# A change to a kernel

A Trainium2 kernel in raw Bass. Each change is traced through the code before it is run; then its result is given, and at the end why.

## The inputs

From the reference program:

~~~python
kernel_name = 'mk_gnn_resnorm_d4_gnn_r32_c1c59d'
~~~

The reference program's inputs, by name, type and shape:

~~~text
x: float32 [3125, 64]
src: int32 [53125]
dst: int32 [53125]
edge_weight: float32 [53125]
edge_weight1: float32 [53125, 1]
node_vec1: float32 [3125, 1]
L0_gnn_W1: float32 [64, 64]
L0_gnn_b1: float32 [64]
L0_gnn_W2: float32 [64, 64]
L0_gnn_b2: float32 [64]
L1_gnn_eW1: float32 [129, 128]
L1_gnn_eb1: float32 [128]
L1_gnn_eW2: float32 [128, 128]
L1_gnn_eb2: float32 [128]
L1_gnn_nW1: float32 [192, 128]
L1_gnn_nb1: float32 [128]
L1_gnn_nW2: float32 [128, 64]
L1_gnn_nb2: float32 [64]
L2_gnn_W1: float32 [64, 1]
L2_gnn_W2: float32 [64, 1]
L2_gnn_W3: float32 [64, 64]
L2_gnn_W4: float32 [64, 192]
L3_gnn_W: float32 [11, 64, 64]
L3_gnn_bias: float32 [64]
~~~

## The kernel

This version passes the check below. Parts that the changes do not touch are left out, as marked.

~~~python
import math
import numpy as np
import concourse.bass as bass
from concourse import mybir
from contextlib import ExitStack, contextmanager
F32, BF16, I32 = mybir.dt.float32, mybir.dt.bfloat16, mybir.dt.int32
ALU = mybir.AluOpType
ACT = mybir.ActivationFunctionType
X = mybir.AxisListType.X
P = 128
V, E, D, H = 3125, 53125, 64, 128
NB = 25
B = V // NB
CH = E // B
W = 18
WIN = P * W
CAP = P
NC = NB + 1
NT = NB * NC
MW = 3128
KMAX = 10
# ... lines 22 to 26 left out
class Steps:
    def __init__(self, eng, sem):
        self.eng, self.sem, self.base, self.n = eng, sem, 0, 0
# ... lines 30 to 33 left out
    def wait(self):
        self.eng.wait_ge(self.sem, self.base + self.n)
def in_pairs(eng, count, body, last=0):
# ... lines 37 to 45 left out
def place_edges(nc, a, c, t):
    with ExitStack() as s:
        sb = lambda n, sh, d: s.enter_context(nc.sbuf_tensor(n, sh, d))
        sem = lambda n: s.enter_context(nc.semaphore(n))
# ... lines 50 to 67 left out
        def load_windows(eng, to, pairs, lo, hi, done):
            with eng.Fori(lo, hi) as b:
                b = b.with_bounds(min_val=lo, max_val=hi - 1)
                first = eng.value_load(start_i[0:1, bass.ds(b, 1)], min_val=0, max_val=E - WIN)
# ... lines 72 to 257 left out
        stage = sb("stage", [P, 2, W], F32)
# ... lines 259 to 333 left out
def edge_tables(nc, c, t, slots, rows_d):
    with ExitStack() as s:
        sb = lambda n, sh, d: s.enter_context(nc.sbuf_tensor(n, sh, d))
        sem = lambda n: s.enter_context(nc.semaphore(n))
        minus = sb("minus", [P, NT], F32)
        row_sb = sb("row_sb", [B, NC, P], BF16)
        ps = [s.enter_context(nc.psum_tensor(f"ps_row{i}", [P, 8, P], BF16)) for i in range(4)]
# ... lines 341 to 377 left out
def l0_inputs(nc, ctx, t):
    sb = lambda n, sh, d: ctx.enter_context(nc.sbuf_tensor(f"L0_{n}", sh, d))
    sem = lambda n: ctx.enter_context(nc.semaphore(f"L0_{n}"))
    l = Bag()
    l.W1, l.W2, l.b1, l.b2 = sb("W1", [D, D], F32), sb("W2", [D, D], F32), sb("b1", [D, 1], F32), sb("b2", [B, D], F32)
    l.groups = [range(g, min(g + 6, NB)) for g in range(0, NB, 6)]
# ... lines 384 to 391 left out
    sb = lambda n, sh, d: ctx.enter_context(nc.sbuf_tensor(f"L1_{n}", sh, d))
# ... lines 393 to 409 left out
def count_matrices(nc, a, c, t, m2_d, l0):
    with ExitStack() as s:
        sb = lambda n, sh, d: s.enter_context(nc.sbuf_tensor(n, sh, d))
        sem = lambda n: s.enter_context(nc.semaphore(n))
        pb = lambda n: s.enter_context(nc.psum_tensor(n, [P, 512], F32))
        POOL = [2, 6]
        DVE = [g for g in range(len(GROUPS)) if g not in POOL]
# ... lines 417 to 420 left out
        stage = [sb(f"codes{i}", [P, NC, 2], F32) for i in range(2)]
# ... lines 422 to 425 left out
        stored = [sem("panel0_stored"), sem("panel1_stored")]
        turn = sb("pool_turn", [P, len(POOL)], F32)
        padded, staged, turns, dve_ready, pool_ready, counted, moved, added, wdone = map(sem, (
            "padded", "codes_staged", "pool_turns", "dve_onehots_ready", "pool_onehots_ready", "counted",
            "blocks_moved", "extras_added", "w_summed"))
        src1 = t.src1[:].rearrange("p (c b) -> p c b", b=NB)
        dst1 = t.dst1[:].rearrange("p (c b) -> p c b", b=NB)
        wparts = t.wparts[:].rearrange("p (c b) k -> p c b k", b=NB)
        with nc.Block() as block:
            @block.gpsimd
            def _(pool):
# ... lines 437 to 440 left out
                pool.sem_inc(pool_ready, 1)
# ... lines 442 to 455 left out
            def _(dve):
                dve.wait_ge(padded, 1)
                dve.sem_inc(added, 1)
# ... lines 459 to 503 left out
            def _(pe):
                pe.sem_inc(counted, 2)
# ... lines 506 to 532 left out
            def _(act):
                act.wait_ge(padded, 1)
                def body(b, k):
                    for g, tiles in enumerate(GROUPS):
                        bank, n = (k * NG + g) % 2, min(len(tiles), NB - tiles[0])
                        act.wait_ge(counted, NG * b + g + 3)
                        if g == 0 and not (isinstance(b, int) and b == 0):
                            act.wait_ge(stored[k], 8 * (b - k) + 16)
# ... lines 541 to 545 left out
            def _(sp):
# ... lines 547 to 550 left out
                sp.dma_start(t.xb[:], a["x"].rearrange("(b p) d -> p b d", p=B)).then_inc(l0.x_in, 16)
                for g in range(2):
                    load_xT(sp, a, l0, g)
                for k in range(2):
                    sp.sem_inc(stored[k], 16)
                def body(b, k):
                    sp.wait_ge(added, b + 2)
                    sp.dma_start(m2_d[bass.ds(b, 1)].rearrange("o p n -> p (o n)"), panel[k][:]).then_inc(stored[k], 16)
                in_pairs(sp, NB, body)
                sp.wait_ge(stored[0], 16 * ((NB + 1) // 2) + 16)
                sp.wait_ge(stored[1], 16 * (NB // 2) + 16)
def spread(pe, nc, mat, ob, parts, ps):
    for kb in range(NB):
        last = nc.tensor.matmul(ps[:, 0:3 * D], mat[0:B, kb, ob * B:ob * B + P],
                                parts[:, kb].rearrange("p r d -> p (r d)"), start=(kb == 0), stop=(kb == NB - 1))
    return last
def split(nc, S, parts, src, rest):
    S(nc.vector.tensor_copy(parts(0), src))
    S.wait()
    S(nc.vector.tensor_tensor(rest, src, parts(0), ALU.subtract))
    S.wait()
    S(nc.vector.tensor_copy(parts(1), rest))
    S.wait()
# ... lines 574 to 577 left out
def normalize(nc, dve, S, y, stats, mv, std, rstd, out, var_ready, std_ready, counted=0, known=0, chunks=1,
              chunk_done=None):
    S.wait()
    for b in range(counted, NB):
        S(nc.vector.bn_stats(stats[:, b, :], y[:, b, :]))
    S.wait()
    for b in range(known, NB):
        last = nc.vector.bn_aggr(mv[:, b, :], stats[:, b, :])
    last.then_inc(var_ready, 1)
    dve.wait_ge(var_ready, 1)
    S(nc.vector.tensor_tensor(y[:], y[:], mv[:, :, 0:1].broadcast_to([B, NB, D]), ALU.subtract))
    dve.wait_ge(std_ready, 1)
    S(nc.vector.reciprocal(rstd[:], std[:]))
    S.wait()
    for blocks in halves(chunks):
        last = nc.vector.tensor_tensor(out[:, blocks], y[:, blocks], rstd[:, blocks].unsqueeze(2).broadcast_to(
            [B, blocks.stop - blocks.start, D]), ALU.mult)
# ... lines 595 to 597 left out
def roots(nc, act, c, mv, std, var_ready, std_ready):
    act.wait_ge(var_ready, 1)
    nc.scalar.activation(std[:], mv[:, :, 1], ACT.Sqrt, bias=c.eps[0:B, :]).then_inc(std_ready, 1)
# ... lines 601 to 603 left out
def gcn_layers(nc, a, c, t, l0, l1):
    with ExitStack() as s:
        sb = lambda n, sh, d: s.enter_context(nc.sbuf_tensor(f"L0_{n}", sh, d))
        sem = lambda n: s.enter_context(nc.semaphore(f"L0_{n}"))
        pb = lambda n: s.enter_context(nc.psum_tensor(f"L0_{n}", [P, 512], F32))
        parts = [sb(f"gparts{i}", [B, NB, 3, D], BF16) for i in range(2)]
        xT, W1, W2, b1, b2, groups = l0.xT, l0.W1, l0.W2, l0.b1, l0.b2, l0.groups
# ... lines 611 to 615 left out
        psA, psT, psZ = ([pb(f"{n}{i}") for i in range(2)] for n in ("psA", "psT", "psZ"))
        h_ready, parts_ready, sums, summed, turned, relued, z_ready, step, xb, y2, var, root = map(
            sem, ("h_ready", "parts_ready", "sums_ready", "sum_kept",
                  "turned", "hidden_ready", "z_ready", "gcn_step", "x_bias", "rows_done", "var_ready", "std_ready"))
        y = t.xa
        with nc.Block() as block:
# ... lines 622 to 628 left out
            def _(pe):
                pe.wait_ge(small_in, 64)
                for g, blocks in enumerate(groups):
                    pe.wait_ge(xT_in[g % 2], 16 * (g // 2 + 1))
                    if g >= 2:
                        pe.wait_ge(parts_ready, g - 1)
# ... lines 635 to 639 left out
                pe.wait_ge(parts_ready, len(groups))
                def turn(b):
# ... lines 642 to 644 left out
                    nc.tensor.transpose(psT[b % 2][0:D, 0:B], sumr[b % 2][:], c.ident[0:B, 0:B]).then_inc(turned, 1)
                def times_w2(b):
                    pe.wait_ge(relued, b + 1)
                    if b >= 2:
                        pe.wait_ge(parts_ready, len(groups) + b - 1)
                    nc.tensor.matmul(psZ[b % 2][0:B, 0:D], hT[b % 2][:], W2[:], start=True, stop=True
                                     ).then_inc(z_ready, 1)
                for b in range(NB):
                    if b >= 2:
                        pe.wait_ge(summed, b - 1)
                    spread(pe, nc, t.mat, b, parts[0], psA[b % 2]).then_inc(sums, 1)
# ... lines 656 to 662 left out
                pe.wait_ge(parts_ready, len(groups) + NB)
                for b in range(NB):
                    if b >= 2:
                        pe.wait_ge(y2, b - 1)
                    spread(pe, nc, t.mat, b, parts[1], psA[b % 2]).then_inc(sums, 1)
            @block.scalar
            def _(act):
                act.wait_ge(small_in, 64)
                for b in range(NB):
                    act.wait_ge(turned, b + 1)
                    if b >= 2:
                        act.wait_ge(z_ready, b - 1)
                    nc.scalar.activation(hT[b % 2][:], psT[b % 2][0:D, 0:B], ACT.Relu, bias=b1[:]).then_inc(relued, 1)
                roots(nc, act, c, mv, std, var, root)
            @block.vector
            def _(dve):
                S = Steps(dve, step)
                def hidden_parts(b):
                    dve.wait_ge(z_ready, b + 1)
                    dve.wait_ge(parts_ready, len(groups) + b)
                    split(nc, S, lambda r: parts[1][:, b, r, :], psZ[b % 2][0:B, 0:D], rest[:, 0, :]
                          ).then_inc(parts_ready, 1)
                dve.wait_ge(small_in, 64)
                dve.wait_ge(x_in, 16)
                nc.vector.tensor_tensor(t.xb[:], t.xb[:], b2[:].unsqueeze(1).broadcast_to([B, NB, D]), ALU.add
                                        ).then_inc(xb, 1)
                for g, blocks in enumerate(groups):
                    n, b = len(blocks), blocks[0]
                    src = psZ[g % 2][0:B, 0:n * D].rearrange("p (b d) -> p b d", d=D)
                    dve.wait_ge(h_ready, g + 1)
                    if g:
                        dve.wait_ge(parts_ready, g)
                    split(nc, S, lambda r: parts[0][:, b:b + n, r, :], src, rest[:, 0:n, :]).then_inc(parts_ready, 1)
                for b in range(NB):
                    dve.wait_ge(sums, b + 1)
                    if b >= 2:
                        dve.wait_ge(turned, b - 1)
                    nc.vector.reduce_sum(sumr[b % 2][:], psA[b % 2][0:B, 0:3 * D].rearrange("p (r d) -> p d r", r=3),
                                         X).then_inc(summed, 1)
# ... lines 702 to 705 left out
                dve.wait_ge(xb, 1)
                for b in range(NB):
                    k = b % 2
                    dve.wait_ge(sums, NB + b + 1)
                    if b == 0:
                        S.wait()
# ... lines 712 to 715 left out
                    S.wait()
                    nc.vector.tensor_tensor(y[:, b, :], sumr[k][:], t.xb[:, b, :], ALU.add).then_inc(y2, 1)
# ... lines 718 to 722 left out
                normalize(nc, dve, S, y, bn, mv, std, rstd, t.xb, var, root, NB - 1, NB - 2
                          ).then_inc(xb, 1)
def edge_network(nc, a, c, t, rows_d, m2_d, w, l2):
    HOT = NC * P
    with ExitStack() as s:
        sb = lambda n, sh, d: s.enter_context(nc.sbuf_tensor(f"L1_{n}", sh, d))
        sem = lambda n: s.enter_context(nc.semaphore(f"L1_{n}"))
        pb = lambda n: s.enter_context(nc.psum_tensor(f"L1_{n}", [P, 512], F32))
# ... lines 731 to 762 left out
        turned, x1t_ready, q_ps, q_cast, q_cut, q_done, prep, wd_set, q_tail = map(sem, (
            "x1_turned", "x1T_ready", "q_ready", "q_cast", "q_cut", "q_split", "prep_step", "wd_parts", "q_tail"))
        rows_in = [sem("rows0_in"), sem("rows1_in")]
        rows = rows_d.rearrange("(f c b r) -> f c b r", f=5, c=NC, r=P)
        one = lambda ap: ap.rearrange("o n -> (o n)")
        def load_rows(sp, b, k):
            for buf, f in ((srow, 0), (drow, 1)):
# ... lines 770 to 772 left out
                sp.dma_start(buf[k][0:B, NB * P:HOT],
                             one(rows[f, NB, bass.ds(b, 1)]).partition_broadcast(B)).then_inc(rows_in[k], 16)
# ... lines 775 to 784 left out
        with nc.Block() as block:
            @block.sync
            def _(sp):
# ... lines 788 to 790 left out
                sp.dma_start(q[B:P], wd3[B:P].unsqueeze(1).broadcast_to([3, NB, 3, H])).then_inc(q_tail, 16)
# ... lines 792 to 796 left out
            def _(pe):
                for g, blocks in enumerate(tile_groups):
# ... lines 799 to 803 left out
                    last.then_inc(turned, 1)
# ... lines 805 to 814 left out
            def _(act):
                for g, blocks in enumerate(tile_groups):
                    act.wait_ge(turned, g + 1)
# ... lines 818 to 821 left out
                for g in range(len(tile_groups) + 1):
                    if g < len(tile_groups):
                        act.wait_ge(q_ps, g + 1)
                        nc.scalar.copy(q_part(g, 0), q_sum(g)).then_inc(q_cast, 1)
                    if g >= 1:
                        act.wait_ge(q_cut, g)
                        nc.scalar.copy(q_part(g - 1, 1), q_rest(g - 1)).then_inc(q_cast, 1)
            @block.vector
            def _(dve):
# ... lines 831 to 833 left out
                dve.wait_ge(turned, len(tile_groups))
                S(nc.vector.tensor_tensor(t.xb[:], t.xb[:], nb2[:].unsqueeze(1).broadcast_to([B, NB, D]), ALU.add))
                dve.wait_ge(wd_set, 1)
                for g in range(len(tile_groups) + 1):
                    if g < len(tile_groups):
# ... lines 839 to 841 left out
                        nc.vector.tensor_tensor(q_rest(g), q_sum(g), q_part(g, 0), ALU.subtract).then_inc(q_cut, 1)
# ... lines 843 to 846 left out
        (panels_in, rows_hot, staged, pre_done, e1_ready, z2_done, biased, silu2_done, cut, e2_ready,
         hot_ready, seg_done, agg_ready, n1_ready, z1_ready, out_ready, out_kept, stats, xs_ready, p_ps, p_ready, var,
         root, step) = map(sem, (
# ... lines 850 to 853 left out
        first = lambda b: isinstance(b, int) and b == 0
# ... lines 855 to 859 left out
        with nc.Block() as block:
# ... lines 861 to 869 left out
            def _(pool):
                def panel(i):
                    pool.wait_ge(pre_done, NG * i + 1)
                    pool.wait_ge(xs_ready, 1)
                    pool.dma_start(t.mat[0:B, bass.ds(i, 1), :].rearrange("p o n -> p (o n)"),
                                   m2_d[bass.ds(i, 1)].rearrange("o p n -> p (o n)")).then_inc(panels_in, 16)
                def cuts(b, k):
                    for g, tiles in enumerate(GROUPS):
# ... lines 878 to 882 left out
                        nc.gpsimd.tensor_tensor(over[bank][:, 0:n], e, high(e), ALU.subtract).then_inc(cut, 1)
# ... lines 884 to 890 left out
            def _(pe):
# ... lines 892 to 959 left out
                for count in (pre_done, n1_ready, out_ready):
                    pe.sem_inc(count, 1)
# ... lines 962 to 971 left out
            def _(act):
                def stage_x(b, k):
                    nc.scalar.copy(xs[k][:], x1T[:, bass.ds(b * B, B)]).then_inc(xs_ready, 1)
# ... lines 975 to 985 left out
                def keep_agg(b, k):
                    act.wait_ge(seg_done, NG * b + NG)
                    act.wait_ge(n1_ready, b + 1)
                    nc.scalar.copy(aggs[k][:], ps_agg[k][:, 0:B]).then_inc(agg_ready, 1)
# ... lines 990 to 1007 left out
                act.sem_inc(agg_ready, 1)
# ... lines 1009 to 1016 left out
            def _(dve):
                S = Steps(dve, step)
                def split_p(b, k):
# ... lines 1020 to 1023 left out
                    dve.wait_ge(step, 3 * b)
                    v = nc.vector
                    v.tensor_copy(pp[k][:, 0, :], ps_p[0:B, 0:H]).then_inc(step, 1)
                    dve.wait_ge(step, 3 * b + 1)
                    v.tensor_tensor(rest[0:B, 0:H], ps_p[0:B, 0:H], pp[k][:, 0, :], ALU.subtract).then_inc(step, 1)
                    dve.wait_ge(step, 3 * b + 2)
                    v.tensor_copy(pp[k][:, 1, :], rest[0:B, 0:H]).then_inc(step, 1)
                    dve.wait_ge(step, 3 * b + 3)
                    v.tensor_tensor(pp[k][:, 2, :], rest[0:B, 0:H], pp[k][:, 1, :], ALU.subtract).then_inc(p_ready, 1)
# ... lines 1033 to 1042 left out
                def rows_to_hot(b, k):
# ... lines 1044 to 1046 left out
                    nc.vector.tensor_copy(codes[k][:, NB:NC], t.src1[:, bass.ds(b + NB * NB, 1)]).then_inc(staged, 1)
# ... lines 1048 to 1096 left out
                for count in (hot_ready, out_kept):
                    dve.sem_inc(count, 1)
# ... lines 1099 to 1114 left out
    sb = lambda n, sh, d: ctx.enter_context(nc.sbuf_tensor(f"L2_{n}", sh, d))
# ... lines 1116 to 1127 left out
def message_layer(nc, a, c, t, m2_d, l2):
    with ExitStack() as s:
        sb = lambda n, sh, d: s.enter_context(nc.sbuf_tensor(f"L2_{n}", sh, d))
        sem = lambda n: s.enter_context(nc.semaphore(f"L2_{n}"))
        pb = lambda n: s.enter_context(nc.psum_tensor(f"L2_{n}", [P, 512], F32))
# ... lines 1133 to 1144 left out
        psT, psM, psZ = ([pb(f"{n}{i}") for i in range(2)] for n in ("psT", "psM", "psZ"))
        psG = pb("psG")
        (nv_in, tail_in, turned, x2t, hmu_ps, hmut, z_ps, parts_ready, nv_set, w_set, g_ps, g_set, sums,
         kept, var, root, step) = map(sem, (
# ... lines 1149 to 1151 left out
        groups = [range(g, min(g + 4, NB)) for g in range(0, NB, 4)]
        cols = lambda g: slice(groups[g][0] * B, (groups[g][-1] + 1) * B)
        z_of = lambda g: psZ[g % 2][0:B, 0:len(groups[g]) * 2 * D].rearrange("p (b d) -> p b d", d=2 * D)
        with nc.Block() as block:
# ... lines 1156 to 1159 left out
            def _(pool):
                pool.wait_ge(nv_in, 16)
                for g in range(len(groups)):
                    nv = feat[D:D + 2, cols(g)]
                    nc.gpsimd.tensor_scalar(nv, nv, c.sign[D:D + 2, :], 0.0, ALU.mult, ALU.max).then_inc(nv_set, 1)
            @block.scalar
            def _(act):
                for b in range(HEAD, NB):
                    act.dma_start(t.mat[0:B, b, :], m2_d[b]).then_inc(tail_in, 16)
                def keep_columns(g):
                    n = len(groups[g])
                    act.wait_ge(turned, g + 1)
                    if g >= 2:
                        act.wait_ge(hmu_ps, g - 1)
                    nc.scalar.copy(x2T[g % 2][:, 0:n * B].rearrange("p (b n) -> p b n", n=B),
                                   psT[g % 2][0:D, 0:n * P].rearrange("p (b n) -> p b n", n=P)[:, :, 0:B]
                                   ).then_inc(x2t, 1)
                keep_columns(0)
                for g, blocks in enumerate(groups):
                    if g + 1 < len(groups):
# ... lines 1180 to 1183 left out
                roots(nc, act, c, mv, std, var, root)
            @block.tensor
            def _(pe):
                def turn(g):
                    if g >= 2:
                        pe.wait_ge(x2t, g - 1)
                    for i, b in enumerate(groups[g]):
                        last = nc.tensor.transpose(psT[g % 2][0:D, i * P:i * P + B], t.xb[:, b, :], c.ident[0:B, 0:B])
                    last.then_inc(turned, 1)
# ... lines 1193 to 1200 left out
                def hidden(g):
                    n = len(groups[g])
# ... lines 1203 to 1210 left out
                for g, blocks in enumerate(groups):
                    k, n = g % 2, len(blocks)
                    if g + 2 < len(groups):
                        turn(g + 2)
                    if g + 1 < len(groups):
                        hidden(g + 1)
                    if g >= 2:
                        pe.wait_ge(parts_ready, g - 1)
# ... lines 1219 to 1226 left out
                pe.wait_ge(parts_ready, len(groups))
                for b in range(NB):
                    if b >= 2:
                        pe.wait_ge(kept, b - 1)
                    spread(pe, nc, t.mat, b, parts, psT[b % 2]).then_inc(sums, 1)
            @block.vector
            def _(dve):
                S = Steps(dve, step)
# ... lines 1235 to 1237 left out
                S(v.tensor_copy(mix[0:D, D:2 * D], c.ident[0:D, 0:D]))
                S(v.tensor_scalar(w1pm[:, D:D + 1], w1c[:], 0.0, None, ALU.max))
                S(v.tensor_scalar(w1pm[:, D + 1:D + 2], w1c[:], -1.0, 0.0, ALU.mult, ALU.max))
                S(v.tensor_scalar(w2pm[:, 0, :], c.ones[0:D, 0:B], w2c[:], 0.0, ALU.mult, ALU.max))
                S(v.tensor_scalar(w2pm[:, 1, :], c.ones[0:D, 0:B], w2c[:], -1.0, ALU.mult, ALU.mult))
                S(v.tensor_scalar(mix[D:D + 2, D:2 * D], mix[D:D + 2, D:2 * D], c.sign[D:D + 2, :], 0.0, ALU.mult,
                                  ALU.max))
                S(v.reduce_sum(we[:], t.wsum[:, :, 0:6].rearrange("p b (s r) -> p b s r", r=3), X))
                S.wait()
                v.tensor_scalar(w2pm[:, 1, :], w2pm[:, 1, :], 0.0, None, ALU.max).then_inc(w_set, 1)
                dve.wait_ge(g_ps, 1)
                v.tensor_copy(ge[:].rearrange("p s d -> p (s d)"), psG[0:B, 0:2 * D])
                v.tensor_copy(mix[D:D + 2, 0:D], psG[D:D + 2, 128:128 + D]).then_inc(g_set, 1)
                for g, blocks in enumerate(groups):
                    n, b = len(blocks), blocks[0]
                    dve.wait_ge(z_ps, g + 1)
                    S(v.tensor_copy(base[:, b:b + n, :], z_of(g)[:, :, D:2 * D]))
                    if g:
                        dve.wait_ge(parts_ready, g)
                    split(nc, S, lambda r: parts[:, b:b + n, r, :], z_of(g)[:, :, 0:D], rest[:, 0:n, :]
                          ).then_inc(parts_ready, 1)
                dve.wait_ge(parts_ready, len(groups))
                for b in range(NB):
                    r = sumr[b % 2][:]
                    dve.wait_ge(sums, b + 1)
                    if b >= 1:
                        dve.wait_ge(kept, b)
                    S(v.reduce_sum(r, psT[b % 2][0:B, 0:3 * D].rearrange("p (r d) -> p d r", r=3), X))
                    S.wait()
                    for i in range(2):
                        S(v.scalar_tensor_tensor(r, ge[:, i, :], we[:, b, i:i + 1], r, ALU.mult, ALU.add))
                        S.wait()
                    S(v.scalar_tensor_tensor(r, r, 0.0, base[:, b, :], ALU.max, ALU.add))
                    S.wait()
                    v.scalar_tensor_tensor(t.xa[:, b, :], r, 0.0, t.xb[:, b, :], ALU.max, ALU.add).then_inc(kept, 1)
                    if b >= 1:
                        S(v.bn_stats(bn[:, b - 1, :], t.xa[:, b - 1, :]))
                    if b >= 2:
                        S(v.bn_aggr(mv[:, b - 2, :], bn[:, b - 2, :]))
                dve.wait_ge(kept, NB)
                normalize(nc, dve, S, t.xa, bn, mv, std, rstd, t.xb, var, root, NB - 1, NB - 2)
def polynomial_layer(nc, a, c, t, out):
    with ExitStack() as s:
        sb = lambda n, sh, d: s.enter_context(nc.sbuf_tensor(f"L3_{n}", sh, d))
        sem = lambda n: s.enter_context(nc.semaphore(f"L3_{n}"))
        pb = lambda n: s.enter_context(nc.psum_tensor(f"L3_{n}", [P, 512], F32))
# ... lines 1284 to 1305 stand in the diff
                sp.dma_start(Wk[:], a["L3_gnn_W"].rearrange("k i o -> i k o")).then_inc(w_in, 16)
                sp.dma_start(bias[:], a["L3_gnn_bias"].partition_broadcast(B)).then_inc(w_in, 16)
                rows = out.rearrange("(b p) d -> p b d", p=B)
                for i, blocks in enumerate(halves(2)):
                    sp.wait_ge(written, i + 1)
                    sp.dma_start(rows[:, blocks], t.xb[:, blocks]).then_inc(stored, 16)
                sp.wait_ge(stored, 32)
            @block.scalar
            def _(act):
                scale_weights = lambda k: nc.scalar.mul(Wk[:, k, :], Wk[:, k, :], 1.0 / math.factorial(k))
                act.wait_ge(deg_set, 1)
                nc.scalar.activation(root_deg[:], safe[:], ACT.Sqrt).then_inc(droot, 1)
                for g, blocks in enumerate(groups):
                    n = len(blocks)
                    if g == 2:
                        act.wait_ge(w_in, 32)
                        scale_weights(KMAX).then_inc(wk_set, 1)
                    act.wait_ge(turned, g + 1)
                    nc.scalar.copy(x3T[:, 4 * g * B:(4 * g + n) * B].rearrange("p (b n) -> p b n", n=B),
                                   psT[g % 2][0:D, 0:n * P].rearrange("p (b n) -> p b n", n=P)[:, :, 0:B]
                                   ).then_inc(x3t, 1)
# ... lines 1327 to 1341 stand in the diff
                def turn(g):
# ... lines 1343 to 1350 stand in the diff
                for g, blocks in enumerate(groups):
                    if g + 2 < len(groups):
                        turn(g + 2)
                    pe.wait_ge(x3t, g + 1)
                    if g >= 2:
                        pe.wait_ge(parts_ready, 4 * (g - 1))
                    for i, b in enumerate(blocks):
                        last = nc.tensor.matmul(psY[g % 2][0:B, i * D:(i + 1) * D], x3T[:, b * B:(b + 1) * B],
# ... lines 1359 to 1372 stand in the diff
                            last = nc.tensor.matmul(ps[:, 0:3 * D], t.mat[0:B, kb, b * B:b * B + P],
                                                    parts[src][:, kb].rearrange("p r d -> p (r d)"),
                                                    start=(kb == 0), stop=(kb == NB - 1))
# ... lines 1376 to 1381 stand in the diff
            def _(dve):
# ... lines 1383 to 1429 stand in the diff
                        v.tensor_tensor(p(2), e, p(1), ALU.subtract).then_inc(parts_ready, 1)
                    assert S.n == NB * PER
                with dve.Fori(0, KMAX, 2) as it:
                    it = it.with_bounds(min_val=0, max_val=KMAX - 2)
                    term(it, 0)
# ... lines 1435 to 1440 stand in the diff
def cleared_semaphores(nc, prefix, *names):
    sems = [nc.alloc_semaphore(name=f"{prefix}_{n}") for n in names]
    yield sems
    nc.clear_and_free_semaphores(sems)
    nc.all_engine_barrier()
def edge_sums(nc, name, g, table, pick, node, acc):
    C = D + 3
    with ExitStack() as s:
        sb = lambda n, sh, d: s.enter_context(nc.sbuf_tensor(f"{name}_{n}", sh, d))
        pick_i, node_f, rows = sb("pick_i", [B, 1], I32), sb("node_f", [B, 1], F32), sb("rows", [B, C], F32)
        ps = s.enter_context(nc.psum_tensor(f"{name}_ps", [P, 4, 512], F32))
        turn = sb("turn", [B, 1], F32)
        cleared, staged, turns, gathered, hot_ready, product, added = s.enter_context(cleared_semaphores(
            nc, name, "cleared", "staged", "turns", "gathered", "onehot_ready", "product", "added"))
        banks = [range(lo, min(lo + 7, NB)) for lo in range(0, NB, 7)]
        with nc.Block() as block:
            @block.vector
            def _(dve):
                nc.vector.memset(acc[:], 0.0).then_inc(cleared, 1)
                dve.wait_ge(cleared, 1)
                for count in (added, turns):
                    dve.sem_inc(count, 1)
                with dve.Fori(0, CH) as it:
                    dve.wait_ge(added, it + 1)
                    dve.wait_ge(turns, it + 1)
                    nc.vector.tensor_copy(pick_i[:], pick[:, bass.ds(it, 1)])
                    nc.vector.tensor_copy(node_f[:], node[:, bass.ds(it, 1)])
                    nc.vector.tensor_copy(rows[:, D:C], g.own[:, bass.ds(it, 1), :].rearrange("p o k -> p (o k)")
                                          ).then_inc(staged, 1)
                    dve.wait_ge(staged, it + 1)
                    nc.vector.tensor_scalar(g.hot[:], g.nodes[:], node_f[:], None, ALU.is_equal
                                            ).then_inc(hot_ready, 1)
                    dve.wait_ge(product, it + 1)
                    for k, blocks in enumerate(banks):
                        n, v = len(blocks), acc[:, blocks[0]:blocks[-1] + 1, :]
                        last = nc.vector.tensor_tensor(
                            v, v, ps[0:B, k, 0:n * C].rearrange("p (b c) -> p b c", c=C), ALU.add)
                    last.then_inc(added, 1)
            @block.gpsimd
            def _(pool):
                with pool.Fori(0, CH) as it:
                    pool.wait_ge(staged, it + 1)
                    nc.gpsimd.tensor_tensor(turn[:], g.ident[0:B, 0:1], g.ident[0:B, 0:1], ALU.add
# ... lines 1484 to 1488 left out
            def _(pe):
                with pe.Fori(0, CH) as it:
                    pe.wait_ge(gathered, 16 * it + 16)
                    pe.wait_ge(hot_ready, it + 1)
                    for k, blocks in enumerate(banks):
                        for i, b in enumerate(blocks):
                            last = nc.tensor.matmul(ps[0:B, k, i * C:(i + 1) * C], g.hot[:, b * B:(b + 1) * B],
                                                    rows[:], start=True, stop=True)
                    last.then_inc(product, 1)
def edge_network_sums(nc, g, p_table, q_table, wd, eb1, eb2, eW2, acc):
    with ExitStack() as s:
        sb = lambda n, sh, d: s.enter_context(nc.sbuf_tensor(f"EN_{n}", sh, d))
# ... lines 1501 to 1504 left out
        ps = s.enter_context(nc.psum_tensor("EN_ps", [P, 4, 512], F32))
# ... lines 1506 to 1508 left out
        (cleared, staged, turns, gathered, summed, h1_ready, turned, h1t_ready, z_ps, z2_ready, h2_ready, hot_ready,
# ... lines 1510 to 1513 left out
        with nc.Block() as block:
            @block.vector
            def _(dve):
                nc.vector.memset(acc[:], 0.0).then_inc(cleared, 1)
                dve.wait_ge(cleared, 1)
                for count in (added, turns):
                    dve.sem_inc(count, 1)
                with dve.Fori(0, CH) as it:
                    dve.wait_ge(added, 2 * it + 1)
                    dve.wait_ge(turns, it + 1)
                    nc.vector.tensor_copy(src_i[:], g.src_i[:, bass.ds(it, 1)])
                    nc.vector.tensor_copy(dst_i[:], g.dst_i[:, bass.ds(it, 1)])
                    nc.vector.tensor_copy(src_f[:], g.src_f[:, bass.ds(it, 1)])
                    nc.vector.tensor_copy(w1[:], g.w1[:, bass.ds(it, 1)]).then_inc(staged, 1)
# ... lines 1528 to 1532 left out
                    nc.vector.scalar_tensor_tensor(pre[:], wd[:], w1[:], pre[:], ALU.mult, ALU.add
# ... lines 1534 to 1538 left out
                    for half in range(2):
                        dve.wait_ge(product, 2 * it + half + 1)
                        for k, blocks in enumerate(banks):
                            n, v = len(blocks), acc[:, blocks[0]:blocks[-1] + 1, half * D:(half + 1) * D]
                            last = nc.vector.tensor_tensor(
                                v, v, ps[0:B, k, 0:n * D].rearrange("p (b c) -> p b c", c=D), ALU.add)
                        last.then_inc(added, 1)
            @block.gpsimd
            def _(pool):
                with pool.Fori(0, CH) as it:
                    pool.wait_ge(staged, it + 1)
                    nc.gpsimd.tensor_tensor(turn[:], g.ident[0:B, 0:1], g.ident[0:B, 0:1], ALU.add
# ... lines 1551 to 1558 left out
            def _(act):
                with act.Fori(0, CH) as it:
                    act.wait_ge(summed, 3 * it + 3)
                    nc.scalar.activation(h1[:], pre[:], ACT.Silu).then_inc(h1_ready, 1)
                    act.wait_ge(turned, it + 1)
                    nc.scalar.copy(h1T[:], ps_t[:, 0:B]).then_inc(h1t_ready, 1)
# ... lines 1565 to 1567 left out
            def _(pe):
                with pe.Fori(0, CH) as it:
                    pe.wait_ge(h1_ready, it + 1)
                    nc.tensor.transpose(ps_t[:, 0:B], h1[:], g.ident[0:B, 0:B]).then_inc(turned, 1)
# ... lines 1572 to 1583 left out
def node_product(nc, name, g, terms, out, bias):
    with ExitStack() as s:
# ... lines 1586 to 1591 left out
        ps = s.enter_context(nc.psum_tensor(f"{name}_ps", [P, 512], F32))
        staged, turned, rows_t, product, kept = s.enter_context(cleared_semaphores(
            nc, name, "staged", "turned", "rowsT_ready", "product", "kept"))
        with nc.Block() as block:
            @block.vector
            def _(dve):
                dve.sem_inc(kept, 1)
# ... lines 1599 to 1608 left out
            def _(pe):
                with pe.Fori(0, NB) as b:
# ... lines 1611 to 1614 left out
                    last.then_inc(turned, 1)
# ... lines 1616 to 1621 left out
            def _(act):
                with act.Fori(0, NB) as b:
                    act.wait_ge(turned, b + 1)
# ... lines 1625 to 1627 left out
def store_rows(nc, name, table, rows):
    with cleared_semaphores(nc, name, "stored") as (stored,), nc.Block() as block:
        @block.sync
        def _(sp):
            sp.dma_start(table.rearrange("(b p) d -> p b d", p=B), rows).then_inc(stored, 16)
            sp.wait_ge(stored, 16)
def add_and_normalize(nc, name, c, g, x, y):
    with ExitStack() as s:
        step, var, root = s.enter_context(cleared_semaphores(nc, name, "norm_step", "var_ready", "std_ready"))
        with nc.Block() as block:
            @block.vector
            def _(dve):
                S = Steps(dve, step)
                S(nc.vector.tensor_tensor(y[:], y[:], x[:], ALU.add))
                normalize(nc, dve, S, y, g.bn, g.mv, g.std, g.rstd, x, var, root).then_inc(root, 1)
# ... lines 1643 to 1645 left out
def any_order(nc, a, c, x, y, out):
    with ExitStack() as s:
        sb = lambda n, sh, d: s.enter_context(nc.sbuf_tensor(f"any_{n}", sh, d))
# ... lines 1649 to 1654 left out
        g.ident = c.ident
# ... lines 1656 to 1659 left out
        nothing = sb("nothing", [B, H], F32)
# ... lines 1661 to 1713 left out
                    v.tensor_scalar(tb("Wk")[:, k, :], tb("Wk")[:, k, :], inv, None, ALU.mult)
# ... lines 1715 to 1740 left out
        with cleared_semaphores(nc, "any_L2_step", "step") as (step,), nc.Block() as block:
            @block.vector
            def _(dve):
# ... lines 1744 to 1748 left out
                S.wait()
# ... lines 1750 to 1753 left out
        with cleared_semaphores(nc, "any_he_step", "step") as (step,), nc.Block() as block:
            @block.vector
            def _(dve):
# ... lines 1757 to 1760 left out
                S.wait()
                v.tensor_tensor(he, he, side, ALU.add)
        node_product(nc, "any_L2e", g, [(z, tb("W4b")[:])], y, nothing[:, 0:D])
        some, dinv = sb("some", [B, NB], F32), sb("dinv", [B, NB], F32)
        root_deg = sb("root_deg", [B, NB], F32)
        with cleared_semaphores(nc, "any_msg", "step", "root") as (step, droot), nc.Block() as block:
            @block.vector
            def _(dve):
# ... lines 1769 to 1773 left out
                S.wait()
                S(v.scalar_tensor_tensor(y[:], y[:], 0.0, hx[:], ALU.max, ALU.add))
                S.wait()
                S(v.tensor_tensor(y[:], y[:], hmu[:], ALU.add))
                S.wait()
                S(v.tensor_scalar(y[:], y[:], 0.0, None, ALU.max))
                dve.wait_ge(droot, 1)
                S(v.reciprocal(dinv[:], root_deg[:]))
                S.wait()
                v.tensor_tensor(dinv[:], dinv[:], some[:], ALU.mult)
            @block.scalar
            def _(act):
                act.wait_ge(step, 1)
                nc.scalar.activation(root_deg[:], dinv[:], ACT.Sqrt).then_inc(droot, 1)
# ... lines 1788 to 1790 left out
        for k in range(KMAX - 1, -1, -1):
# ... lines 1792 to 1798 left out
            with cleared_semaphores(nc, f"any_term{k}", "step") as (step,), nc.Block() as block:
                @block.vector
                def _(dve):
# ... lines 1802 to 1804 left out
                    S.wait()
# ... lines 1806 to 1816 left out
        sb = lambda n, sh, d: ctx.enter_context(nc.sbuf_tensor(n, sh, d))
# ... lines 1818 to 1821 left out
        c.ident, c.ident_bf = sb("ident", [P, P], F32), sb("ident_bf", [P, P], BF16)
        c.placed_i = sb("placed_i", [1, 1], I32)
        c.eps = sb("eps", [P, 1], F32)
        t.src1 = sb("src1", [P, NT], F32)
# ... lines 1826 to 1828 left out
        t.xa, t.xb = sb("xa", [B, NB, D], F32), sb("xb", [B, NB, D], F32)
# ... lines 1830 to 1856 left out
def kernel(**inputs):
# ... lines 1858 to 1860 left out
    src, dst = np.asarray(inputs["src"]), np.asarray(inputs["dst"])
# ... lines 1862 to 1876 left out
~~~

## The check

Each version is built for the chip and then run in the instruction-level simulator with its race detector on. The run must end, and the outputs must be finite and agree with the reference within bounds. A version can fail by a data race, a semaphore race, a deadlock, NaN or inf, wrong values, a read of memory that it has not written, or a refusal by the build. The simulator fills memory that was never written with NaN and refuses most reads of bytes that still belong to an earlier tile.

## Change 1, to the kernel above

~~~diff
--- before.py
+++ after.py
@@ -1284,22 +1284,28 @@
         parts = [sb(f"parts{i}", [B, NB, 3, D], BF16) for i in range(2)]
         x3T = sb("x3T", [D, V], F32)
         Wk, bias, w_in = sb("Wk", [D, KMAX + 1, D], F32), sb("bias", [B, D], F32), sem("weights_in")
-        wk = [sb(f"wk{i}", [D, D], F32) for i in range(2)]
-        some, root_deg, dinv = sb("some", [B, NB], F32), sb("root_deg", [B, NB], F32), sb("dinv", [B, NB], F32)
-        safe = sb("safe", [B, NB], F32)
+        some, root_deg, scale = sb("some", [B, NB], F32), sb("root_deg", [B, NB], F32), sb("scale", [B, NB], F32)
+        wk = sb("wk", [D, 2 * D], F32)
+        safe, scale2 = sb("safe", [B, NB], F32), sb("scale2", [B, NB], F32)
         sumr, diff, rest = ([sb(f"{n}{i}", [B, D], F32) for i in range(2)] for n in ("sumr", "diff", "rest"))
         old = lambda lo, hi: t.src1[0:B, lo * NB:hi * NB].rearrange("p (b s) -> p b s", s=hi - lo)
         bn, mv = old(0, 6), old(6, 8)
         std, rstd = t.src1[0:B, 8 * NB:9 * NB], t.src1[0:B, 9 * NB:10 * NB]
         scaled = t.src1[0:B, 10 * NB:10 * NB + 4 * D].rearrange("p (b d) -> p b d", d=D)
-        psT, psA, psY = ([pb(f"{n}{i}") for i in range(2)] for n in ("psT", "psA", "psY"))
-        (turned, x3t, wk_set, wk_staged, deg_set, droot, y_ps, parts_ready, sums, bank_free, var, root, step, written,
-         stored) = map(sem, (
-             "x3_turned", "x3T_ready", "Wk_scaled", "wk_staged", "deg_set", "deg_root", "y_product", "parts_ready",
-             "sums_ready", "bank_read", "var_ready", "std_ready", "poly_step", "out_written", "out_stored"))
+        x_last = t.src1[0:B, 10 * NB + 4 * D:10 * NB + 6 * D]
+        psA = [pb(f"psA{i}") for i in range(2)]
+        psX = [pb(f"psX{i}") for i in range(6)]
+        psT, psY = psX[0:2], psX[2:4]
+        product_of = lambda b: (psX[b // 4][0:B, b % 4 * 2 * D:(b % 4 + 1) * 2 * D] if b < 24 else
+                                psA[0][0:B, 256:256 + 2 * D])
+        (turned, x3t, wk_set, wk_staged, last_kept, deg_set, droot, scaled_in, y_ps, parts_ready, sums, bank_free, xw_ready, xw_used, var,
+         root, step, written, stored) = map(sem, (
+             "x3_turned", "x3T_ready", "Wk_scaled", "wk_staged", "last_kept", "deg_set", "deg_root", "x3_scaled", "y_product", "parts_ready",
+             "sums_ready", "bank_read", "xw_ready", "xw_used", "var_ready", "std_ready", "poly_step", "out_written",
+             "out_stored"))
         groups = [range(g, min(g + 4, NB)) for g in range(0, NB, 4)]
         y = t.xa
-        PER = 6
+        PER = 4
         with nc.Block() as block:
             @block.sync
             def _(sp):
@@ -1327,15 +1333,17 @@
                 for k in range(1, KMAX):
                     last = scale_weights(k)
                 last.then_inc(wk_set, 1)
-                def stage(it, k):
-                    act.wait_ge(sums, NB * it + 1)
-                    nc.scalar.copy(wk[k][:], Wk[:, bass.ds(KMAX - 1 - it, 1), :].rearrange("p o d -> p (o d)")
-                                   ).then_inc(wk_staged, 1)
+                def stage(first):
+                    for i in range(2):
+                        nc.scalar.copy(wk[:, i * D:(i + 1) * D],
+                                       Wk[:, bass.ds(first + i, 1), :].rearrange("p o d -> p (o d)")
+                                       ).then_inc(wk_staged, 1)
                 act.wait_ge(wk_set, 2)
-                with act.Fori(0, KMAX, 2) as it:
-                    it = it.with_bounds(min_val=0, max_val=KMAX - 2)
-                    stage(it, 0)
-                    stage((it + 1).with_bounds(min_val=1, max_val=KMAX - 1), 1)
+                stage(KMAX - 2)
+                with act.Fori(0, KMAX - 2, 2) as it:
+                    it = it.with_bounds(min_val=0, max_val=KMAX - 4)
+                    act.wait_ge(sums, NB * it + NB + 1)
+                    stage(KMAX - 4 - it)
                 roots(nc, act, c, mv, std, var, root)
             @block.tensor
             def _(pe):
@@ -1343,8 +1351,9 @@
                     if g >= 2:
                         pe.wait_ge(x3t, g - 1)
                     for i, b in enumerate(groups[g]):
-                        last = nc.tensor.transpose(psT[g % 2][0:D, i * P:i * P + B], t.xb[:, b, :], c.ident[0:B, 0:B])
+                        last = nc.tensor.transpose(psT[g % 2][0:D, i * P:i * P + B], y[:, b, :], c.ident[0:B, 0:B])
                     last.then_inc(turned, 1)
+                pe.wait_ge(scaled_in, 1)
                 turn(0)
                 turn(1)
                 pe.wait_ge(wk_set, 1)
@@ -1359,14 +1368,21 @@
                                                 Wk[:, KMAX, :], start=True, stop=True)
                     last.then_inc(y_ps, 1)
                 pe.sem_inc(sums, 1)
+                pe.wait_ge(parts_ready, NB)
+                def products(it):
+                    pe.wait_ge(wk_staged, it + 2)
+                    pe.wait_ge(xw_used, NB * it + 1)
+                    for b in [NB - 1] + list(range(NB - 1)):
+                        last = nc.tensor.matmul(product_of(b), x3T[:, b * B:(b + 1) * B], wk[:], start=True,
+                                                stop=True)
+                        if b in (NB - 1, NB - 2):
+                            last.then_inc(xw_ready, 1)
                 def term(it, src):
                     for b in range(NB):
                         ps = psA[(NB * src + b) % 2]
                         pe.wait_ge(bank_free, NB * it + b + 1)
-                        if b == 0:
-                            pe.wait_ge(wk_staged, it + 1)
-                        nc.tensor.matmul(ps[0:B, 256:256 + D], x3T[:, b * B:(b + 1) * B], wk[src][:], start=True,
-                                         stop=True)
+                        if b == 0 and src == 0:
+                            pe.wait_ge(last_kept, it + 2)
                         for kb in range(NB):
                             if b == 0:
                                 pe.wait_ge(parts_ready, NB * it + kb + 1)
@@ -1376,6 +1392,7 @@
                         last.then_inc(sums, 1)
                 with pe.Fori(0, KMAX, 2) as it:
                     it = it.with_bounds(min_val=0, max_val=KMAX - 2)
+                    products(it)
                     term(it, 0)
                     term((it + 1).with_bounds(min_val=1, max_val=KMAX - 1), 1)
             @block.vector
@@ -1383,47 +1400,62 @@
                 S = Steps(dve, step)
                 v = nc.vector
                 dve.sem_inc(bank_free, 2)
+                dve.sem_inc(xw_used, 1)
                 deg = t.wsum[:, :, WP - 1]
                 S(v.tensor_scalar(some[:], deg, 0.0, None, ALU.is_gt))
                 v.tensor_scalar(safe[:], deg, 1.0, None, ALU.max).then_inc(deg_set, 1)
                 dve.wait_ge(droot, 1)
-                S(v.reciprocal(dinv[:], root_deg[:]))
+                S(v.reciprocal(scale2[:], safe[:]))
+                S(v.reciprocal(scale[:], root_deg[:]))
                 S.wait()
-                S(v.tensor_tensor(dinv[:], dinv[:], some[:], ALU.mult))
-                S.wait()
+                v.tensor_tensor(y[:], t.xb[:], scale[:].unsqueeze(2).broadcast_to([B, NB, D]), ALU.mult
+                                ).then_inc(scaled_in, 1)
                 for g, blocks in enumerate(groups):
                     n, b = len(blocks), blocks[0]
                     dve.wait_ge(y_ps, g + 1)
                     if g:
                         dve.wait_ge(parts_ready, 4 * g)
                     y_in = psY[g % 2][0:B, 0:n * D].rearrange("p (b d) -> p b d", d=D)
-                    S(v.tensor_tensor(scaled[:, 0:n, :], y_in, dinv[:, b:b + n].unsqueeze(2).broadcast_to([B, n, D]),
+                    S(v.tensor_tensor(scaled[:, 0:n, :], y_in, some[:, b:b + n].unsqueeze(2).broadcast_to([B, n, D]),
                                       ALU.mult))
                     S(v.tensor_copy(y[:, b:b + n, :], y_in))
                     S.wait()
                     split(nc, S, lambda r: parts[0][:, b:b + n, r, :], scaled[:, 0:n, :], scaled[:, 0:n, :]
                           ).then_inc(parts_ready, n)
                 dve.wait_ge(w_in, 32)
-                dve.wait_ge(turned, len(groups))
                 S(v.tensor_tensor(t.xb[:], t.xb[:], bias[:].unsqueeze(1).broadcast_to([B, NB, D]), ALU.add))
                 start = S.n
+                def less(b, src):
+                    half = slice((1 - src) * D, (2 - src) * D)
+                    v.tensor_tensor(diff[b % 2][:], (product_of(b) if b < NB - 1 else x_last)[:, half], y[:, b, :],
+                                    ALU.subtract).then_inc(xw_used, 1)
                 def term(it, src):
                     S.base, S.n = start + NB * PER * it, 0
+                    if src == 0:
+                        dve.wait_ge(xw_ready, it + 1)
+                        for i in range(2):
+                            v.tensor_copy(x_last[:, i * D:(i + 1) * D], product_of(NB - 1)[:, i * D:(i + 1) * D]
+                                          ).then_inc(last_kept, 1)
+                        dve.wait_ge(xw_ready, it + 2)
+                        dve.wait_ge(last_kept, it + 2)
+                    less(0, src)
                     for b in range(NB):
                         k = b % 2
                         ps, r, d, e = psA[(NB * src + b) % 2], sumr[k][:], diff[k][:], rest[k][:]
                         p = lambda i: parts[1 - src][:, b, i, :]
+                        u, mine = y[:, b, :], some[:, b:b + 1]
                         dve.wait_ge(sums, NB * it + b + 2)
                         dve.wait_ge(parts_ready, NB * it + NB + b)
-                        S(v.reduce_sum(r, ps[0:B, 0:3 * D].rearrange("p (r d) -> p d r", r=3), X))
-                        v.tensor_tensor(d, ps[0:B, 256:256 + D], y[:, b, :], ALU.subtract).then_inc(bank_free, 1)
+                        v.reduce_sum(r, ps[0:B, 0:3 * D].rearrange("p (r d) -> p d r", r=3), X).then_inc(bank_free, 1)
+                        if b + 1 < NB:
+                            less(b + 1, src)
                         dve.wait_ge(bank_free, NB * it + b + 3)
-                        S(v.scalar_tensor_tensor(y[:, b, :], r, dinv[:, b:b + 1], d, ALU.mult, ALU.add))
+                        dve.wait_ge(xw_used, NB * it + b + 2)
+                        S(v.scalar_tensor_tensor(u, r, scale2[:, b:b + 1], d, ALU.mult, ALU.add))
                         S.wait()
-                        S(v.tensor_scalar(p(0), y[:, b, :], dinv[:, b:b + 1], None, ALU.mult))
-                        S(v.tensor_scalar(r, y[:, b, :], dinv[:, b:b + 1], None, ALU.mult))
+                        S(v.tensor_scalar(p(0), u, mine, None, ALU.mult))
                         S.wait()
-                        S(v.tensor_tensor(e, r, p(0), ALU.subtract))
+                        S(v.scalar_tensor_tensor(e, u, mine, p(0), ALU.mult, ALU.subtract))
                         S.wait()
                         S(v.tensor_copy(p(1), e))
                         S.wait()
@@ -1435,6 +1467,8 @@
                     term((it + 1).with_bounds(min_val=1, max_val=KMAX - 1), 1)
                 S.base, S.n = start + NB * PER * KMAX, 0
                 dve.wait_ge(parts_ready, NB * (KMAX + 1))
+                S(v.tensor_tensor(y[:], y[:], root_deg[:].unsqueeze(2).broadcast_to([B, NB, D]), ALU.mult))
+                S.wait()
                 S(v.tensor_tensor(y[:], y[:], t.xb[:], ALU.add))
                 normalize(nc, dve, S, y, bn, mv, std, rstd, t.xb, var, root, chunks=2, chunk_done=written)
 @contextmanager
~~~

### Trace

1. The hunks in order.
 - Allocations: `dinv` becomes `scale`; `scale2` is added; `wk` becomes one [64,128] tile; `x_last` is a slice of `t.src1`. PSUM becomes `psA` (2) plus `psX` (6), with `psT` and `psY` aliasing `psX[0:4]`. Semaphores `last_kept`, `scaled_in`, `xw_ready`, `xw_used` are added, and PER goes from 6 to 4.
 - ACT: `stage` copies two weight matrices per pair of terms.
 - PE: `turn` reads `y` instead of `t.xb`; `products` computes 25 products of 128 columns; `term` loses its own product.
 - DVE: `y` is prescaled, the wait on `turned` goes, `less` and the `x_last` copies are added, the update uses `scale2` and `some`, and `y` is multiplied by `root_deg` at the end.

2. Space and names. Eight tensors of [128,512] fp32 take 2 KiB each, which is 8 banks, exactly PSUM. Any bank held outside this function would break that; the printed `psum_tensor` calls all sit in their own function's `ExitStack`. SBUF grows by `scale2`, 100 bytes a partition. `x_last` covers columns 506 to 634 of `src1`, whose width is 25*26 = 650; `scaled` ends at 506 and `rstd` at 250. The semaphore tuple has 19 names and the string tuple 19.

3. Product shapes. `product_of(23)` is `psX[5][0:125, 384:512]`, ending exactly at the bank edge. `product_of(24)` is `psA[0][0:125, 256:384]`, beside the sum columns 0:192. lhsT is [64,125] and rhs [64,128], fp32 into PSUM. Four `start=True` matmuls share a bank; the Trainium skill's PSUM page says the flag clears bits and not data, and none of these accumulates, so earlier products survive.

4. Weight staging. `stage(8)` puts Wk[8] in columns 0:64 and Wk[9] in 64:128. `less` with src 0 takes 64:128 and src 1 takes 0:64, so term 0 uses Wk[9] and term 1 uses Wk[8], as the old `KMAX - 1 - it` did. The loop trips it = 0, 2, 4, 6 stage 6, 4, 2, 0; with the first that is five stages for five `products`. Is `wk` overwritten while PE reads it? ACT waits `sums >= 25*it+26`; with the initial 1 that is term `it` complete, after `products(it)` in PE order. PE waits `wk_staged >= it+2`: 2, 4, ..., 10. Counts match.

5. Prescale and transposes. `scale` and `scale2` finish at `S.wait()`; `safe` is finished because `droot` follows `deg_set`. PE waits `scaled_in >= 1` before `turn(0)`. DVE later overwrites `y` for group g by `tensor_copy(y[:, b:b + n, :], y_in)`. Could PE still be transposing that group? DVE waits `y_ps >= g+1`, from a matmul that waited `x3t >= g+1`, which ACT gives only after `turned`. Closed. With PE no longer reading `t.xb`, the removed `turned` wait protects nothing: the only reader before the bias add is the DVE prescale, whose completion leads through `scaled_in` to `y_ps`.

6. Reuse of the psX banks at it = 0. `psT` was read by ACT, and PE waited for every `x3t`. `psY` was read by DVE, and `pe.wait_ge(parts_ready, NB)` comes after all the splits, each behind an `S.wait()` covering both `y_in` reads. The first `xw_used >= 1` is met by the `sem_inc`.

7. Reuse at it = 2. PE waits `xw_used >= 51`: 1 plus 25 from term 0 and 25 from term 1, so every `less` that reads a `psX` slice has read it. The first matmul, b = 24, writes `psA[0]`. Who last read that bank? In term 1 the bank is (25+b)%2, so block 23 used `psA[0]` and block 24 used `psA[1]`. Is `reduce_sum` of block 23 finished? PE's last `bank_free` wait, 25*1+25 = 50, covers 48 reductions, through block 22 only. The 51st `xw_used` comes from `less(24, 1)`, issued after `reduce_sum` of block 23 and reading `x_last`. The skill's VectorE page says a next op does not start until the pipe empties, with an exception for a next op that is not held.

8. That exception needs one more test for step 7. The reduction's reads of PSUM enter the pipe before the later instruction's reads, in a strict FIFO queue; the documented hazard of that page is a stale read after a write, whereas here only the read of `psA[0]` must be over. `less(24)` must also stream and write 64 elements before incrementing. The order holds on this in-order engine.

9. Handing block 24 to `x_last`. DVE waits `xw_ready >= it+1` (1, 3, 5, 7, 9), given by the b = 24 matmul, then copies the two halves, each incrementing `last_kept`. Meanwhile PE writes only `psX`. PE's `term(it, 0)` waits `last_kept >= it+2` before writing `psA[0]`, so there is no bank conflict. DVE waits `xw_ready >= it+2`, met by b = 23, the last product, before `less(0)`. The old `x_last` was last read by `less(24,1)`, whose completion PE needed before the next `products`.

10. The DVE loop. Before block b, `xw_used` must reach 25*it+b+2: initial 1 plus b+1 of this term, so `diff[b%2]` is written. `bank_free` must reach 25*it+b+3: initial 2 plus b+1 reductions, so `r` is written. `less(b+1)` overwrites `diff[(b+1)%2]`, last read by the update of block b-1, which an `S.wait()` closed. It reads `y[:, b+1]`, not yet updated in this term. At b = 24 no further `less` is issued, so the count per term is 25. S calls per block: the update, `p(0)`, `e`, `p(1)`, making 4 = PER, so the assertion of 100 per term holds.

11. Deadlock at the turn of a pair. PE at `products(2)` needs `less(24)` of term 1, which needs `sums` for block 23, already issued. `wk_staged` = 4 needs only term 0. DVE's term 2 waits for `xw_ready` 3, which PE then gives. No cycle. At the end, it = 8 needs `xw_used >= 201` and `wk_staged >= 10`, both reached.

12. Operands. `less` has one PSUM tensor and one SBUF tensor. All SBUF inputs start at partition 0. `scalar_tensor_tensor(e, u, mine, p(0), mult, subtract)` gives u*some - p0, with a [B,1] fp32 scalar.

13. Algebra. With u = y/sqrt(safe), the old y' = dinv*A(dinv*y) + xW - y becomes u' = some*A(some*u)/safe + xW/sqrt(safe) - u. The code omits the outer `some`; it matters only for a node of degree zero whose row still receives edges. The lines that fill `wsum` are left out, but a mean degree of 17 makes such a node unlikely. The last multiply by `root_deg` undoes the scale; its `S.wait()` precedes the bias add, and x3T is prescaled so xW carries the factor.

14. Weighing. No count disagrees, and every bank handover has a wait. The riskiest new access is the b = 24 product into `psA[0]` at the start of a pair, closed by `pe.wait_ge(xw_used, NB * it + 1)` through DVE order. What remains is an unseen PSUM holder or a detector stricter about step 7. The forecast is a pass.

Verdict before the run: it passes the check (chance of passing: 87 in 100).

### Result

The version passed the check. It also gave the right result on a Trainium2 chip.

## Why change 1 passed

A near version failed with a data race:

~~~text
PsumBankConflict: PSUM bank conflict (core 0): DVE READ(L3_psA0) and the earlier PE WRITE(L3_psA0) both use PSUM bank 0, partitions 0-31, and nothing orders them: the earlier instruction is PE instruction #10364 and engine DVE is only synchronized with PE instructions through #10341.
Prior Instruction I-8626 :  PE Matmult out=[dt.float32@L3_psA0_set:[[512, 128], [1, 192]]] in=[dt.bfloat16@L3_parts0_set+4224:[[4800, 125], [1, 192]], dt.bfloat16@mat_set+71816:[[78200, 125], [1, 128]]] start_tensor_calc=False stop_tensor_calc=False tile_size=(128, 128) tile_position=(0, 0) 
[cut]
~~~

From that version to this one (the hunks that bear on the fault; 2 others are left out):

~~~diff
--- before.py
+++ after.py
@@ -1292,4 +1293,5 @@
         std, rstd = t.src1[0:B, 8 * NB:9 * NB], t.src1[0:B, 9 * NB:10 * NB]
         scaled = t.src1[0:B, 10 * NB:10 * NB + 4 * D].rearrange("p (b d) -> p b d", d=D)
+        x_last = t.src1[0:B, 10 * NB + 4 * D:10 * NB + 6 * D]
         psA = [pb(f"psA{i}") for i in range(2)]
         psX = [pb(f"psX{i}") for i in range(6)]
@@ -1297,7 +1299,7 @@
         product_of = lambda b: (psX[b // 4][0:B, b % 4 * 2 * D:(b % 4 + 1) * 2 * D] if b < 24 else
                                 psA[0][0:B, 256:256 + 2 * D])
-        (turned, x3t, wk_set, deg_set, droot, scaled_in, y_ps, parts_ready, sums, bank_free, xw_ready, xw_used, var,
+        (turned, x3t, wk_set, wk_staged, last_kept, deg_set, droot, scaled_in, y_ps, parts_ready, sums, bank_free, xw_ready, xw_used, var,
          root, step, written, stored) = map(sem, (
-             "x3_turned", "x3T_ready", "Wk_scaled", "deg_set", "deg_root", "x3_scaled", "y_product", "parts_ready",
+             "x3_turned", "x3T_ready", "Wk_scaled", "wk_staged", "last_kept", "deg_set", "deg_root", "x3_scaled", "y_product", "parts_ready",
              "sums_ready", "bank_read", "xw_ready", "xw_used", "var_ready", "std_ready", "poly_step", "out_written",
              "out_stored"))
@@ -1356,13 +1369,12 @@
                     last.then_inc(y_ps, 1)
                 pe.sem_inc(sums, 1)
-                pe.wait_ge(wk_set, 2)
                 pe.wait_ge(parts_ready, NB)
                 def products(it):
+                    pe.wait_ge(wk_staged, it + 2)
                     pe.wait_ge(xw_used, NB * it + 1)
-                    for b in range(NB):
-                        last = nc.tensor.matmul(
-                            product_of(b), x3T[:, b * B:(b + 1) * B],
-                            Wk[:, bass.ds(KMAX - 2 - it, 2), :].rearrange("p o d -> p (o d)"), start=True, stop=True)
-                        if b >= NB - 2:
+                    for b in [NB - 1] + list(range(NB - 1)):
+                        last = nc.tensor.matmul(product_of(b), x3T[:, b * B:(b + 1) * B], wk[:], start=True,
+                                                stop=True)
+                        if b in (NB - 1, NB - 2):
                             last.then_inc(xw_ready, 1)
                 def term(it, src):
@@ -1370,4 +1382,6 @@
                         ps = psA[(NB * src + b) % 2]
                         pe.wait_ge(bank_free, NB * it + b + 1)
+                        if b == 0 and src == 0:
+                            pe.wait_ge(last_kept, it + 2)
                         for kb in range(NB):
                             if b == 0:
@@ -1413,10 +1427,16 @@
                 start = S.n
                 def less(b, src):
-                    v.tensor_tensor(diff[b % 2][:], product_of(b)[:, (1 - src) * D:(2 - src) * D], y[:, b, :],
+                    half = slice((1 - src) * D, (2 - src) * D)
+                    v.tensor_tensor(diff[b % 2][:], (product_of(b) if b < NB - 1 else x_last)[:, half], y[:, b, :],
                                     ALU.subtract).then_inc(xw_used, 1)
                 def term(it, src):
                     S.base, S.n = start + NB * PER * it, 0
                     if src == 0:
+                        dve.wait_ge(xw_ready, it + 1)
+                        for i in range(2):
+                            v.tensor_copy(x_last[:, i * D:(i + 1) * D], product_of(NB - 1)[:, i * D:(i + 1) * D]
+                                          ).then_inc(last_kept, 1)
                         dve.wait_ge(xw_ready, it + 2)
+                        dve.wait_ge(last_kept, it + 2)
                     less(0, src)
                     for b in range(NB):
~~~

The weakest place is block 24's product: `product_of(24)` is `psA[0][0:B, 256:384]`, in the bank that also takes the sums.

In the near version `less(24, 0)` read it there, issued while DVE was at block 23. PE's block 24 of an even term also uses `psA[(0 + 24) % 2]`, which is `psA[0]`. Its wait, `bank_free >= 25*it + 25`, is met by the initial 2 plus 23 reductions (blocks 0 to 22), so nothing ordered those sums and that read against each other.

The message shows a PE matmul into `L3_psA0`, 192 columns wide, reading `L3_parts0`, so a src 0 term. Its `mat` offset 71816 is 22*3128 + 24*125, so the write is block 24's sum at `kb` 22. It names the DVE side only as a read of `L3_psA0`, but DVE is synchronized only through the PE instruction 23 earlier, which by that count is block 23's last matmul; the only DVE read of that bank issued after the wait for block 23 and before the wait for block 24 is `less(24, 0)`. The columns are disjoint, but the Trainium skill's PSUM page sets the rule: collisions count by bank and quadrant, not address.

Here block 24's product is issued first and both halves are copied to `x_last` after `xw_ready >= it + 1`. Meanwhile PE writes only `psX`, and `pe.wait_ge(last_kept, it + 2)` holds the sums until both copies finish. `less(24)` then reads SBUF.

The trace in hindsight. The forecast was right. Step 9 decided it, with the `last_kept` handover of block 24; step 14 ranked another access, the next pair's write to `psA[0]`, as riskiest.

Step 12 is false in "`less` has one PSUM tensor and one SBUF tensor": for b = 24 the operands are `x_last` and `y`, both SBUF. Both start at partition 0, so the operand stays legal.

Step 8 inferred the DVE read order from incomplete rules, and step 13 guessed about degrees because the lines filling `wsum` are left out. The simulator accepted the first and the chip result was right; a zero-degree node was not shown to be run. Step 14's doubt about another PSUM holder is settled by the build.

To carry over. When a value is parked in a PSUM bank that later matmuls also write, check its last read against each such write by bank and quadrant, even where the columns are disjoint.
